# A change to a kernel

A Trainium2 kernel in raw Bass. Each change is traced through the code before it is run; then its result is given, and at the end why.

## The inputs

From the reference program:

~~~python
kernel_name = 'mk_gnn_resnorm_d1_gnn_r16_bf87d7'
_drawn_inputs = setup_inputs
def setup_inputs(seed: int=0):
    np.random.seed(seed)
    _w = jnp.asarray
    def _rec_inputs():
        import jax
        import jax.numpy as jnp
        _gk = jax.random.key(seed)
        x = 0.0002542 + 0.9999 * jax.random.normal(jax.random.fold_in(_gk, 1), (6250, 128), jnp.float32)
        src = jax.random.randint(jax.random.fold_in(_gk, 2), (100000,), 0, 6250, jnp.int32)
        dst = jnp.minimum((6250 * jax.random.uniform(jax.random.fold_in(_gk, 3), (100000,)) ** 2.0).astype(jnp.int32), 99999)
        _o = jnp.argsort(dst, stable=True)
        src = src[_o]
        dst = dst[_o]
        edge_type_4 = jax.random.randint(jax.random.fold_in(_gk, 12), (100000,), 0, 4, jnp.int32)
        return (x, src, dst, edge_type_4)
    x, src, dst, edge_type_4 = _rec_inputs()
    def _L0_gnn_setup():
        import jax, jax.numpy as jnp
        import numpy as np
        N_NODES = 6250
        N_EDGES = 40000
        D = 128
        N_REL = 4
        N_LAYERS = 3
        def _rgcn_conv(x, edge_index, edge_type, W, root, bias):
            src, dst = (edge_index[0], edge_index[1])
            x_src = x[src]
            out = x @ root + bias
            for r in range(N_REL):
                mask = (edge_type == r).astype(x.dtype)
                s = jax.ops.segment_sum(x_src * mask[:, None], dst, num_segments=N_NODES)
                c = jax.ops.segment_sum(mask, dst, num_segments=N_NODES)
                mean = s / jnp.maximum(c, 1.0)[:, None]
                out = out + mean @ W[r]
            return out
        key = jax.random.key(seed)
        k = jax.random.split(key, 6)
        edge_index = jax.random.randint(k[0], (2, N_EDGES), 0, N_NODES, dtype=jnp.int32)
        edge_type = jax.random.randint(k[1], (N_EDGES,), 0, N_REL, dtype=jnp.int32)
        x_init = jax.random.normal(k[2], (N_NODES, D), dtype=jnp.float32)
        scale = 1.0 / np.sqrt(D)
        weights = jax.random.normal(k[3], (N_LAYERS, N_REL, D, D), dtype=jnp.float32) * scale
        roots = jax.random.normal(k[4], (N_LAYERS, D, D), dtype=jnp.float32) * scale
        biases = jax.random.normal(k[5], (N_LAYERS, D), dtype=jnp.float32) * 0.01
        return {'edge_index': edge_index, 'edge_type': edge_type, 'x_init': x_init, 'weights': weights, 'roots': roots, 'biases': biases}
    _L0_gnn_all = _L0_gnn_setup()
    _L0_gnn_in = {k: v for k, v in _L0_gnn_all.items() if k in ('weights', 'roots', 'biases')}
    del _L0_gnn_all
    return {'x': x, 'src': src, 'dst': dst, 'edge_type_4': edge_type_4, 'L0_gnn_weights': _L0_gnn_in['weights'], 'L0_gnn_roots': _L0_gnn_in['roots'], 'L0_gnn_biases': _L0_gnn_in['biases']}
def setup_inputs(seed=0):
    import zlib
    import numpy as np
    out = dict(_drawn_inputs(seed))
    spreads = {}
    factors = {'L0_gnn_biases': 7.639}
    for name, (base, spread) in spreads.items():
        noise = np.random.default_rng([zlib.crc32(name.encode()), seed]).standard_normal(out[name].shape)
        drawn = base * np.exp(spread * noise) if base else spread * noise
        out[name] = jnp.asarray(drawn.astype(out[name].dtype))
    for name, factor in factors.items():
        out[name] = (out[name] * factor).astype(out[name].dtype)
    return out
~~~

## The kernel

This version passes the check below. Parts that the changes do not touch are left out, as marked.

~~~python
import itertools
import math
import numpy as np
import concourse.bass as bass
import concourse.mybir as mybir
from contextlib import ExitStack
F32 = mybir.dt.float32
I32 = mybir.dt.int32
U8 = mybir.dt.uint8
BF16 = mybir.dt.bfloat16
F16 = mybir.dt.float16
F32R = mybir.dt.float32r
ALU = mybir.AluOpType
ACT = mybir.ActivationFunctionType
AX = mybir.AxisListType
P = 128
D = 128
NR = 4
NL = 3
# ... lines 20 to 26 stand in the diff
STRAIGHT = 3
BANK = 4
REACH = 50, 68, 86, 128
STRIDES = 107, 122, 128
LAG, ENDING, BEHIND, SPREAD, TURN, EASE, ROWS = 12.0, 100.0, 20.0, 10.0, 6.0, 4.0, 1.5
CH, PIECE, TAHEAD, LATER = 4, 2, 4, 2
GATHER = 1.36, 1.25
LAST = 10
class Plan:
    def __init__(self, N, E):
        self.N, self.E = N, E
        self.NP = NP = -(-E // RW)
        self.NG = NG = -(-E // 512)
        self.NT = -(-E // P)
        self.NB = NB = -(-N // P)
        node = lambda g: N * (g / NG) ** 2
        self.need = [max(0, int((node(g) - 96) // P)) for g in range(2 * NP)]
        self.win = []
        g = 0
        while len(self.win) < max(WINDOWS):
            h, w = g, len(self.win)
            while h + 1 < NG // 2 and node(h + 1) - node(g) <= SPAN and (w < DENSE or h < g + FOUR):
                h += 1
            if h == g:
                break
            m = (h - g) * 512 * (P if w < DENSE else BUCKET) / N
            c = math.ceil((m + 4.8 * math.sqrt(m)) / P)
            if w >= DENSE and c > 1:
                break
            self.win.append((g, h, c))
            g = h
        self.stride = []
        for a, b, _ in self.win:
            m = node(b) - node(a)
            self.stride.append(min(c for c in STRIDES if c == P or m * (1 + 4.3 / math.sqrt(512 * (b - a))) + 1 <= c))
        self.strides = sorted(set(self.stride))
        self.TH = 4 * g
        self.D = min(DENSE, len(self.win))
        self.NK = -(-N // BUCKET)
        self.parts = [NB if w < self.D else self.NK for w in range(len(self.win))]
        self.slot0, n = [], 0
        self.at, m = [], 0
        for (_, _, c), k in zip(self.win, self.parts):
            self.slot0.append(n)
            self.at.append(m)
            n += c * k
            m += k
        self.NSL, self.WB = n, m
        self.quads = [list(range(a, min(a + 4, self.NK))) for a in range(0, self.NK, 4)]
        self.duos = [list(range(a, min(a + 2, self.NK))) for a in range(0, self.NK, 2)]
        self.W = [min(w, len(self.win)) for w in WINDOWS]
        self.G1 = [self.win[w - 1][1] for w in self.W]
        self.sparse = [list(range(a, NG)) for a in self.G1]
        self.straight = range(self.W[0], self.W[0] + STRAIGHT)
        assert self.straight.stop <= len(self.win)
        self.sparse[0] = list(range(self.win[self.straight.stop - 1][1], NG))
        g = self.sparse[0][0]
        span = [node(h + 1) - node(h) for h in range(2 * NP)]
        self.reach = [min(c for c in REACH if c == P or s * (1 + 5.5 / math.sqrt(512)) + 2 <= c) for s in span]
        self.reach[:g] = [P] * g
        self.reaches = sorted(set(self.reach[g:NG]))
        assert P not in self.reaches
        self.KH = []
        self.most = np.full(2 * NP, 2.0 * FAR, np.float32)
        for w, g in zip(self.W, self.G1):
            last = self.win[w - 1][0]
            k = min(NB, max(int(node(last) + 40) // P + 2, int(node(g) + 40) // P + 1))
            self.most[last] = min(self.most[last], P * (k - 1))
            if g < NG:
                self.most[g] = min(self.most[g], P * k - 1)
            self.KH.append(k)
        self.chunks = [list(range(a, min(a + CH, NB))) for a in range(0, NB, CH)]
        self.pieces = [list(range(a, min(a + PIECE, NB))) for a in range(0, NB, PIECE)]
        self.phases, cur = [], []
        for w, (a, b, _) in enumerate(self.win):
            n = (b - self.win[cur[0]][0]) * 4 if cur else 0
            if cur and (w == self.D or n * self.parts[w] > 110 * NB or len(cur) * self.parts[w] > 256 - self.parts[w]):
                self.phases.append(cur)
                cur = []
            cur.append(w)
        self.phases.append(cur)
        self.binned = [range(self.W[li - 1] if li else 0, self.W[li]) for li in range(NL)]
        self.built = [range(min(b.start, self.D), min(b.stop, self.D)) for b in self.binned]
        self.second = [[(w not in self.binned[li]) and (self.binned[li].start - w) % 2 == 0 for w in range(self.W[li])]
                       for li in range(NL)]
# ... lines 112 to 118 stand in the diff
def constants(N, E):
    pl = Plan(N, E)
    e = np.arange(P, dtype=np.float32)
    return {
        "c_ident": np.eye(P, dtype=np.float32),
        "c_iota": np.tile(e, (P, 1)),
        "c_tri": np.stack([(e[None, :] < e[:, None]), (e[:, None] < e[None, :])], 1).astype(np.float32),
        "c_col": np.stack([N + e, NR * N + e, e, e + P, -e, -(e + P), np.ones(P)], 1).astype(np.float32),
        "c_need": (P * np.array(pl.need, np.float32)).reshape(pl.NP, 2),
        "c_most": np.concatenate([pl.most.reshape(pl.NP, 2), np.array(pl.reach, np.float32).reshape(pl.NP, 2) - 1], 1),
        "c_odd": np.tile(np.concatenate([odd_rows(c, np.float32) for c in pl.reaches]), (P, 1)),
        "c_odd16": np.tile(np.concatenate([odd_rows(NR * c, np.float16) for c in pl.strides]), (P, 1)),
        "c_irep": np.tile(np.repeat(np.arange(max([P] + [c * pl.NB for _, _, c in pl.win]), dtype=np.float16), 4), (P, 1)),
    }
def schedule(pl, R, first, spare):
    land = 2.5
    NPC = len(pl.pieces)
    NX = -(-pl.NB // 4)
    layers = []
    def cost(li, it):
        if it[0] == "X":
            return 0.0, 0.7, 0.7
        if it[0] == "P":
            c, k = pl.win[it[1]][2], pl.parts[it[1]]
            return 4 * (0.12 + c * 0.04), 1.1 + 4 * (0.07 + c * k / 960), 0.8 + 0.2 * c
        if it[0] == "C":
            c, m = pl.win[it[1]][2], len(pl.pieces[it[2]])
            if it[1] in pl.built[li]:
                return m * (0.44 + 0.22 * c), 0.44 * m * c, 1.0 * m
            return m * 0.44, 0.0, 0.4 * m
        if it[0] == "T":
            return 0.3, 0.0, 0.0
        if it[0] in "BD":
            m, half = len(pl.duos[it[2]]), pl.shared[li]
            return (0.23 if it[0] == "B" else 0.46) * m, (0.45 if half else 0.36) * m, (0.3 if half else 0.44) * m
        return {"N": (0.0, 2.0, 0.0), "M": (0.0, 0.0, 0.0), "F": (0.0, 0.7, 0.0), "G": (0.9, 0.6, 0.0)}[it[0]]
    for li in range(NL):
        W, KH, sparse = pl.W[li], pl.KH[li], pl.sparse[li]
        NS = len(sparse)
        ntile = [min(4, pl.NT - 4 * g) for g in sparse]
        gather = GATHER[li > 0]
        start = START_PE if li == 0 else 0.0
        pe = dve = act = start
        pool = START_POOL if li == 0 else 0.0
        arrive, eaten, items = [], [], []
        dense = []
        bins = lambda w: [("P", w, g) for g in range(pl.win[w][0], pl.win[w][1])]
        xs = [("X", li, b) for b in range(NX)]
        if 0 in pl.binned[li]:
            for n, it in enumerate(bins(0)):
                dense.append(it)
# ... lines 170 to 177 stand in the diff
            for k in range(NPC):
                if li and w == 0 and k % 2 == 0:
                    dense.append(("X", li, k // 2))
                dense.append(("C", w, k))
                if k == 6 and w:
                    dense.append(("G", w - 1))
                while nxt and (many - len(nxt)) * (NPC - 6) < many * (k + 1):
                    dense.append(nxt.pop(0))
                if k == NPC - 4:
                    dense.append(("M", w))
                    if w + 1 in pl.binned[li]:
                        dense.append(("N", w + 1))
                if k == NPC - 2 and w + 1 == pl.D and w + 1 < W:
                    dense.append(("T", w + 1, 0))
            dense.append(("F", w))
        ND = len(pl.duos)
        for w in range(pl.D, W):
            nxt = bins(w + 1) if w + 1 in pl.binned[li] else []
            many = len(nxt)
            for k in range(ND):
                if k % 2 == 0 and k // 2 + 1 < len(pl.quads):
                    dense.append(("T", w, k // 2 + 1))
                elif k == ND - 1 and w + 1 < W:
                    dense.append(("T", w + 1, 0))
                dense.append(("B", w, k))
                if k:
                    dense.append(("D", w, k - 1))
                if k == 3:
                    dense.append(("G", w - 1))
                while nxt and (many - len(nxt)) * (ND - 4) < many * (k + 1):
                    dense.append(nxt.pop(0))
                if k == ND - 3:
                    dense.append(("M", w))
                    if w + 1 in pl.binned[li]:
                        dense.append(("N", w + 1))
            dense += [("D", w, ND - 1), ("F", w)]
        dense.append(("G", W - 1))
        pace = max(1.0, (pool + sum(ntile) * gather - start - ENDING) / sum(max(cost(li, it)) for it in dense))
        due = start
        done, late = KH, list(range(KH))
        after = [min([c for c in range(1, W) if pl.need[pl.win[c][0]] > k], default=W) for k in late]
        ready, row_at = [], 0.0
        batch, batches, added = [], [], [0, 0]
        log = [(-1e9, 0)]
        if li == 0:
            items.append(("A", tuple(("Z", w) for w in pl.straight)))
        def summed(it):
            nonlocal batch
            if not batch and len(batches) > 1:
                flush()
            items.append(it)
            batch.append((it, pe))
            if len(batch) >= (BANK if NS - len(eaten) > LAST else 2):
                batches.append(batch)
                batch = []
        def flush():
            b = batches.pop(0)
            items.append(("A", tuple(it for it, _ in b)))
            for it, _ in b:
                added[it[0] == "G"] += 1
            log.append((pe, added[0]))
        def settled():
            m = 0
            while m < len(late) and (added[1] >= after[late[m]] if after[late[m]] < W else added[1] == W and full >= KH):
                m += 1
            return m
        def step_pool():
            nonlocal pool
            n = len(arrive)
            if n >= NS:
                return False
            before = n - R
            if li == 0:
                before = -1 if n < first else n - R
            if before >= len(eaten):
                return False
            pool = max(pool, eaten[before] if before >= 0 else 0.0) + ntile[n] * gather
            arrive.append(pool + land)
            return True
        while True:
# ... lines 258 to 324 left out
            elif nx and (free or nx[0] != "G") and (nx[0] != "C" or li or n >= min(spare, NS)) and (n == NS or (nx[0] == "X" and not li) or due <= pe):
# ... lines 326 to 330 left out
                if nx[0] == "F" and nx[1] + 1 < min(W, pl.D) and not pl.second[li][nx[1]] and not pl.second[li][nx[1] + 1]:
# ... lines 332 to 336 left out
            elif n < NS or dense:
# ... lines 338 to 342 left out
                elif not step_pool():
                    assert nx
# ... lines 345 to 353 left out
def rgcn_kernel(nc, x, src, dst, typ, weights, roots, biases, c_ident, c_iota, c_tri, c_col, c_need,
                c_most, c_odd, c_odd16, c_irep, out):
    N, E = x.shape[0], src.shape[0]
    pl = Plan(N, E)
# ... lines 358 to 360 left out
    NK = NR * N
# ... lines 362 to 375 left out
    W = len(pl.win)
    NCH, NPC = len(pl.chunks), len(pl.pieces)
# ... lines 378 to 381 left out
    wbase = [sum(pl.W[:li]) for li in range(NL)]
# ... lines 383 to 387 left out
    assert set(pl.stride[:pl.D]) == {pl.stride[0]}
    DN, NKB, NQD, ND = pl.D, pl.NK, len(pl.quads), len(pl.duos)
    CUT = 4 * pl.win[DN - 1][1]
# ... lines 391 to 410 left out
    for li, items in enumerate(layers):
        for n, it in enumerate(items):
# ... lines 413 to 420 left out
            elif it[0] == "C" and it[1] in pl.built[li]:
# ... lines 422 to 451 left out
    for li, items in enumerate(layers):
# ... lines 453 to 455 left out
    piece_no, chunk_no = {}, {}
    for li, items in enumerate(layers):
        for it in items:
            if it[0] == "C":
                piece_no[li, it] = len(piece_no)
                chunk_no.setdefault((li, it[1], it[2] // 2), len(chunk_no))
    cbase = [sum(1 for l, _ in piece_no if l < li) for li in range(NL)]
# ... lines 463 to 465 left out
    f_no = {(li, ("F", w)): wbase[li] + w for li in range(NL) for w in range(pl.W[li])}
    pairs, first_of, of_block, last_of = [], {}, {}, {}
    for li, it in ((li, it) for li, items in enumerate(layers) for it in items):
        if it[0] == "C" and it[1] in pl.built[li]:
            _, w, k = it
            first_of[it] = len(pairs)
            for i in pl.pieces[k]:
                of_block[w, i] = len(pairs)
                pairs += [(w, i, j) for j in range(pl.win[w][2])]
            first_of[it, "end"] = last_of[w] = len(pairs)
    batch_of, batches = {}, []
    for v, (w, _, _) in enumerate(pairs):
        if not batches or len(batches[-1]) == 4 or pairs[batches[-1][0]][0] != w:
            batches.append([])
        batch_of[v] = (len(batches) - 1, len(batches[-1]))
        batches[-1].append(v)
    ctx = ExitStack()
    with ctx:
        sb = lambda name, shape, dt=F32: ctx.enter_context(nc.sbuf_tensor(name, shape, dt))
        ps = lambda name, shape: ctx.enter_context(nc.psum_tensor(name, shape, F32))
        sem = lambda name: ctx.enter_context(nc.semaphore(name))
        ctx.enter_context(nc.allow_non_contiguous_dma("the biases and the rows' edges, one element a partition"))
        Y = [nc.dram_tensor(f"ytab{i}", [NK, D], F32).ap() for i in range(2)]
        h_dram = [x] + [nc.dram_tensor(f"hrows{li}", [N, D], F32).ap() for li in range(1, NL)]
        acc_dram = nc.dram_tensor("acc_dram", [(NB + 1) * P, D], F32).ap()
        NC = -(-(NK + P) // P)
        cnt_dram = nc.dram_tensor("cnt_dram", [NC * P, 1], F32).ap()
        w_dram = [nc.dram_tensor(f"w_dram{w}", [NR, pl.stride[w]], F32).ap() for w in range(W)]
        small_counts = [w > 0 and pl.win[w][2] <= 2 for w in range(DN)]
        a_dram = [nc.dram_tensor(f"a_dram{w}", [P, NB * KD], U8 if small_counts[w] else F16).ap() for w in range(DN)]
        kept = [g for g in range(NG) if g >= min(pl.G1[1:])]
        s_dram = {g: nc.dram_tensor(f"s_dram{g}", [P, 4 * (pl.reach[g] + 1)], F32).ap() for g in kept}
        stores, loads = {}, {}
        for n, (li, g) in enumerate(sgroups):
            if li == 0 and g in s_dram:
                stores[n] = 16 * (1 + sum(m % NS == n % NS for m in stores))
            if li:
                loads[n] = 16 * (1 + sum(m % NS == n % NS for m in loads))
        ident, iota = sb("ident", [P, P]), sb("iota", [P, P])
        dumpc = sb("dumpc", [P, 7])
        ident16 = sb("ident16", [P, P], F16)
        rows3 = lambda z, n: z.rearrange("p (a c) -> p a c", a=3)[:, :, 0:(n + 1) // 3]
        run3 = lambda z: z.rearrange("p (a c) -> p a c", a=3)
        odd_f, odd_h = sb("odd_f", [P, sum(c + 4 for c in pl.reaches)]), sb("odd_h", [P, sum(NR * c + 4 for c in pl.strides)], F16)
        key_at = [sum(NR * c + 4 for c in pl.strides[:j]) for j in range(len(pl.strides))]
        keys_of = {c: rows3(odd_h[:, o:o + NR * c + 4], NR * c) for o, c in zip(key_at, pl.strides)}
        odd_at = [sum(c + 4 for c in pl.reaches[:j]) for j in range(len(pl.reaches))]
        odd_of = {c: rows3(odd_f[:, o:o + c + 4], c) for o, c in zip(odd_at, pl.reaches)}
        irep = sb("irep", [P, 4 * max([P] + width)], F16)
        need_t, most_t = sb("need_t", [NP, 2]), sb("most_t", [NP, 4])
        ends = sb("ends", [NP, 2, 2, 2])
        cin = sb("cin", [NP, 2, 2])
        chk = sb("chk", [NP, 8])
        viol = sb("viol", [P, 4])
        basew = sb("basew", [P, W + 1])
        starts = [g for g, _, _ in pl.win] + [pl.win[-1][1]]
        cfirst = sb("cfirst", [NP, 2, NR])
        cfi = sb("cfi", [NP, 3, 2, 2], I32)
        cf4 = sb("cf4", [NR, 2, NP])
        delta, most_w, over_by = sb("delta", [P, W]), sb("most_w", [P, W]), sb("over_by", [P, W])
        flag_i = sb("flag_i", [1, 1], I32)
        flagf = sb("flagf", [1, 2])
        brow = sb("brow", [1, 2, NP], I32)
        idxc = sb("idxc", [P, NT4], I32)
        relc, wc = sb("relc", [P, NT4]), sb("wc", [P, NT4])
        val0, val1 = sb("val0", [P, TH], F16), sb("val1", [P, TH])
        colc = sb("colc", [P, TH], F16)
        place = sb("place", [P, 2, TH], F16)
        B = sb("node", [P, NW])
        wt = sb("wt", [P, NL, NR, D])
        rt = sb("rt", [P, NL, D])
        bt = sb("bt", [P, NL])
        ring = sb("ring", [P, R * 512])
        slot_size = [4 * P if b in XS else 4 * (max(pl.reaches) + 1) for b in range(NS)]
        slot_at = [sum(slot_size[:b]) for b in range(NS + 1)]
        S = sb("S", [P, slot_at[NS]])
        flat = lambda a, b: S[:, slot_at[a]:slot_at[b]]
        tri = flat(2, 5)[:, NT4:NT4 + 2 * P].rearrange("p (a c) -> p a c", a=2)
        lower, upper = tri[:, 0, :], tri[:, 1, :]
# ... lines 545 to 556 stand in the diff
        recr, reck = sb("recr", [P, NSL], F16), sb("reck", [P, NSL])
        WB = pl.WB
        OH = max(NO * (KD + 2) // 2 + NQ * 2 * P, 2 * 2 * 4 * P)
        PBW = 8 * P + 12 * max(width)
        vsize = max(NR * P + OH + NPB * PBW // 2, 4 * WB + 4 * TH + 4 * (NP + 2) + TH // 2)
        with nc.sbuf_tensor("V", [P, vsize], F32) as V:
            pass
        sb("V_products", [P, NR * P])
        oT = sb("oT", [P, 2, 2, 4 * P], F32R)
        sb("V_rest", [P, vsize - NR * P - 2 * 2 * 4 * P])
        cap, tot, offs, adj = (V[:, i * WB:(i + 1) * WB] for i in range(4))
        blk, tmpi, tmp2 = (V[:, 4 * WB + i * TH:4 * WB + (i + 1) * TH].bitcast(I32) for i in range(3))
        relw = V[:, 4 * WB + 3 * TH:4 * WB + 4 * TH]
        rowt = V[0:2, 4 * WB + 4 * TH:4 * WB + 4 * TH + 4 * (NP + 2)].rearrange("r (a b c) -> r a b c", a=2, b=2)
        blk16 = V[:, 4 * WB + 4 * TH + 4 * (NP + 2):4 * WB + 4 * TH + 4 * (NP + 2) + TH // 2].bitcast(F16)
        ms = V[:, 0:NR * P]
        vfree = 4 * WB + 4 * TH + 4 * (NP + 2) + TH // 2
        in_v = (NR * P + OH + NPB * PBW // 2 - vfree) // P
        in_s = 4 * len(XS)
        in_w = in_s + in_v
        ohk = V[:, NR * P:NR * P + NO * (KD + 2) // 2].bitcast(F16).rearrange("p (v c) -> p v c", v=NO)[:, :, 0:KD + 1]
        ohs = V[:, NR * P + OH - NQ * 2 * P:NR * P + OH].bitcast(F16).rearrange("p (b c i) -> p b c i", b=NQ, i=4)
        by4 = lambda z: z.rearrange("p (c i) -> p c i", i=4)
        pb = V[:, NR * P + OH:NR * P + OH + NPB * PBW // 2].bitcast(F16).rearrange("p (v c) -> p v c", v=NPB)
        pbp = lambda v: by4(pb[:, v, 0:4 * P])
        pbn = lambda v: by4(pb[:, v, 4 * P:8 * P])
        pbc = lambda v, n: by4(pb[:, v, 8 * P:8 * P + 8 * n])
        pbe = lambda v, n: by4(pb[:, v, 8 * P + 8 * max(width):8 * P + 8 * max(width) + 4 * n])
        st = sb("st", [P, 4, 6])
        mv = sb("mv", [P, 4, 2])
        sd = sb("sd", [P, 4])
        rs = sb("rs", [P, 4])
        relmax = st[0:NP, 0, 0:2]
        epst = sb("epst", [P, 1])
        zx = yst[:, :, 0:NR * D].rearrange("p s (j f) -> p s j f", f=D)
        scn = pl.SCN
        RX = RW + 2
        early = 10 * RX + (scn + 1) // 2
        room = early + P + 2 * (NP + 2)
        KX = [NR * pl.stride[w] for w in pl.straight]
        tail_at, OX = room + NB * P, max(KX) + 2
        with nc.sbuf_tensor("rows", [P, tail_at + NOX * OX], F32) as U:
            pass
        okx = [U[:, tail_at + b * OX:tail_at + (b + 1) * OX] for b in range(NOX)]
        xe = [flat(s, s + 1)[:, 0:k] for s, k in zip(XS, KX)]
        xn = U[:, room:room + NB * P].rearrange("p (k f) -> p k f", f=D)
        onesf = U[:, early:early + P]
        carry = U[0:2, early + P:early + P + 2 * (NP + 2)].rearrange("r (a c) -> r a c", a=2)
        row = lambda i, dt=F32: U[0:NP, i * RX:i * RX + RW].bitcast(dt)
        a_src, a_typ, a_idx, a_dstf, a_rel = row(0, I32), row(1, I32), row(3), row(4), row(5)
        a_dstx = U[0:NP, 2 * RX:3 * RX].bitcast(I32)
        a_dst = a_dstx[:, 1:RW + 1]
        odd, upper2, own, vB, vA = row(0, I32), row(1, I32), row(7), row(8), row(9)
        T0, T1, T2 = row(3), row(4), row(5)
        mine, high, low, a_w = row(5, I32), row(8, I32), row(9, I32), row(6)
        sc = U[:, 10 * RX:10 * RX + (scn + 1) // 2].bitcast(F16)
        m16 = U[:, 6 * RX:6 * RX + (scn + 1) // 2].bitcast(F16)
        mask0 = ring[:, 0:(scn + 1) // 2].bitcast(F16)
        brep = U[:, 3 * RX:3 * RX + (scn + 1) // 2].bitcast(F16)
        rep_of = lambda i: brep[:, 0:pl.span[i] * pl.parts[pl.phases[i][0]]].rearrange("p (b t) -> p b t", t=pl.span[i])
        xs = sb("xs", [P, 2, NB, D], F32R)
        with nc.sbuf_tensor("afull", [P, AF, PIECE, KD], F32R) as afull:
            pass
        gs = sb("gs", [P, 2, 2 * 2 * D], F32R)
        okb = sb("okb", [P, 6, NR * P + 2], F32R)
        over = 2 * 4 * D + 6 * (NR * P + 2)
        if over < AF * PIECE * KD:
            sb("afull_rest", [P, AF * PIECE * KD - over])
        over = max(over, AF * PIECE * KD)
        aring = sb("aring", [P, AS, CH, KD], F16)
        def counts(w, s):
            if small_counts[w]:
                return aring[:, s].rearrange("p i c -> p (i c)").bitcast(U8)[:, 0:CH * KD].rearrange("p (i c) -> p i c", c=KD)
            return aring[:, s]
        rest = tail_at + NOX * OX - (2 * NB * P + over + AS * CH * KD // 2)
        if rest > 0:
            sb("rest", [P, rest])
        psGR, psRB = ps("psGR", [P, 512]), ps("psRB", [P, 512])
        psG, psR = psGR[:, 0:P], psRB[:, 0:P]
# ... lines 636 to 640 left out
        assert RW == 1024
# ... lines 642 to 647 left out
        def x_row(j):
# ... lines 649 to 652 left out
            if j < in_t:
                l, r = divmod(j - in_w, NR + 1)
                return wt[:, 1 + l, r, :] if r < NR else rt[:, 1 + l, :]
# ... lines 656 to 658 left out
        names = ("s_e0 s_e1 s_e2 s_k0 s_k1 s_c s_x0 s_x1 s_x2 s_b s_w0 s_w1 s_fill s_idx s_dst s_tot s_prod s_end s_car s_aw s_vio "
                 "s_tp s_tev s_fl s_small s_sm s_st s_xt s_pb s_pc s_pv s_pu "
                 "s_ym s_rm s_yev s_rev s_tA s_tV s_S s_pe s_acc s_fin s_sq s_sd s_no s_v2 s_v3 "
                 "s_mask s_copy s_rep s_bd s_oh s_dn s_fd s_fp s_wd s_mb s_xa s_cv tSP tPE tACT tDVE tPOOL gd gp s_xw s_n1 "
# ... lines 663 to 729 left out
        def sync_engine(e):
# ... lines 731 to 755 left out
            assert n2 == N_E2
# ... lines 757 to 761 left out
            e.dma_start(wt[:, 1:3].rearrange("i l r o -> i (l r) o"), weights[1:3].rearrange("l r i o -> i (l r) o")).then_inc(q["s_w1"], 16)
# ... lines 763 to 788 left out
        def sp_fast(e):
            last_piece = {cc: piece_no[li, ("C", w, min(2 * k + 1, NPC - 1))] for (li, w, k), cc in chunk_no.items()}
            def load_chunk(li, w, k):
                cc = chunk_no[li, w, k]
                if cc >= AS:
                    e.wait_ge(q["s_cv"], last_piece[cc - AS] + 1)
# ... lines 795 to 815 left out
            for li, items in enumerate(layers):
                order = [(w, k) for w in range(min(pl.W[li], DN)) if w not in pl.built[li] for k in range(NCH)]
# ... lines 818 to 856 left out
                for it in items:
# ... lines 858 to 889 left out
                    elif it[0] == "C":
# ... lines 891 to 893 left out
                        if w in pl.built[li] and piece_no[li, it] == last_piece[cc]:
                            e.wait_ge(q["s_cv"], last_piece[cc] + 1)
                            e.dma_start(a_view(w, k), counts(w, cc % AS)[:, 0:len(pl.chunks[k]), :]).then_inc(s_as[cc % AS], 16)
                        while li and order and last_piece[chunk_no[li, 0, 0] + loaded - AS] <= piece_no[li, it] + TAHEAD:
# ... lines 898 to 975 left out
        def pe_block(e, li, k):
# ... lines 977 to 986 left out
            e.matmul(y_bank(li, k)[0:bw[k], :], h, wt[:, li].rearrange("i r o -> i (r o)"),
# ... lines 988 to 1037 left out
        def tensor_engine(e):
# ... lines 1039 to 1089 left out
            assert NPH == 4
# ... lines 1091 to 1125 left out
        def pe_turned(e, v):
            e.wait_ge(q["s_xe"], v + 1)
            for r in range(NR):
                c = pl.stride[pl.straight[v]]
                last = e.matmul(psRB[:, v * P:v * P + c], wt[:, 0, r, :], xe[v][:, r * c:(r + 1) * c], start=(r == 0), stop=(r == NR - 1))
            last.then_inc(q["s_xg"], 1)
        def pe_fast(e):
# ... lines 1133 to 1136 left out
            for li, items in enumerate(layers):
                for pos, it in enumerate(items):
# ... lines 1139 to 1161 left out
                    elif it[0] == "C":
# ... lines 1163 to 1169 left out
                    elif it[0] == "G":
# ... lines 1171 to 1173 left out
                        for r in range(NR):
                            c = pl.stride[it[1]]
                            last = e.matmul(o, wt[:, li, r, :], ms[:, r * c:(r + 1) * c], start=(r == 0), stop=(r == NR - 1))
# ... lines 1177 to 1185 left out
        def pe_bins(e, w, g):
            a, b, _ = pl.win[w]
            n, v = width[w], g % NPB
            if g == a and w:
                e.wait_ge(q["s_n1"], w)
                li = [li for li in range(NL) if w in pl.binned[li]][0]
                taken = [v for v in range(pl.W[li]) if pl.second[li][v]]
# ... lines 1193 to 1204 left out
        def pe_chunk(e, li, it):
            _, w, kc = it
            cc = piece_no[li, it]
# ... lines 1208 to 1215 left out
            built = w in pl.built[li]
            bank = banks_of(li, w)
            def dense(slot, i, t_at, ends):
                m = bw[i]
                a = afull[0:m, slot, i % PIECE, :]
                if built:
# ... lines 1222 to 1226 left out
            if not built:
                e.wait_ge(q["s_cv"], cc + 1)
# ... lines 1229 to 1242 left out
            while kc == NPC - 1 and behind:
# ... lines 1244 to 1306 left out
        def scalar_engine(e):
            e.dma_start(ident[:], c_ident).then_inc(q["s_c"], 16)
            e.dma_start(xn[:, 0:nxt0, :], x[0:nxt0 * P, :].rearrange("(k p) f -> p k f", p=P)).then_inc(q["s_x0"], 16)
            e.dma_start(wt[:, 0], weights[0].rearrange("r i o -> i r o")).then_inc(q["s_w0"], 16)
# ... lines 1311 to 1356 left out
            assert fresh == [2, 3] and len(pl.phases) == 4
# ... lines 1358 to 1375 left out
        def act_fast(e):
# ... lines 1377 to 1398 left out
            for li, items in enumerate(layers):
                order = [it for it in items if it[0] == "C"]
                turned = set()
                def turn(it):
                    if it in turned or it[1] in pl.built[li]:
                        return
                    turned.add(it)
                    n, cc, m = piece_no[li, it], chunk_no[li, it[1], it[2] // 2], len(pl.pieces[it[2]])
# ... lines 1407 to 1411 left out
                    e.activation(afull[:, n % AF, 0:m, :], counts(it[1], cc % AS)[:, o:o + m, :], ACT.Copy).then_inc(q["s_cv"], 1)
# ... lines 1413 to 1423 left out
                for pos, it in enumerate(items):
                    if held and (it[0] in "ELXFPBY" or widened >= LATER or (it[0] == "C" and it[1] in pl.built[li])):
# ... lines 1426 to 1452 left out
                    elif it[0] == "F" and it[1] + 1 == DN and it[1] + 1 < pl.W[li]:
                        if not by_dve(*spread):
                            e.wait_ge(q["s_dn"], piece_no[li, ("C", it[1], NPC - 1)] + 1)
                            apart(*spread)
                        spread = None
                    elif it[0] == "C" and it[1] not in pl.built[li]:
                        n = it[1] * NPC + it[2]
# ... lines 1460 to 1462 left out
                    elif it[0] == "C" and it[1] in pl.built[li]:
                        _, w, kc = it
                        n, cc = piece_no[li, it], chunk_no[li, w, kc // 2]
# ... lines 1466 to 1478 left out
                        e.activation(counts(w, cc % AS)[:, half:half + m, :], afull[:, n % AF, 0:m, :], ACT.Copy).then_inc(q["s_cv"], 1)
# ... lines 1480 to 1495 left out
        def vector_engine(e):
# ... lines 1497 to 1573 left out
            def rank_scan(i):
# ... lines 1575 to 1580 left out
                if i == 0:
                    e.tensor_copy(basew[:], psGR[:, 400:400 + W + 1])
# ... lines 1583 to 1615 left out
            def records():
# ... lines 1617 to 1624 left out
                link(e.tensor_tensor(delta[:], basew[:, 1:W + 1], basew[:, 0:W], ALU.subtract))
# ... lines 1626 to 1628 left out
                for c, ws in itertools.groupby(range(W), lambda w: pl.stride[w]):
# ... lines 1630 to 1749 left out
        def dve_fast(e):
# ... lines 1751 to 1799 left out
            built = [0]
            def onehots(upto):
                while built[0] < min(upto, len(pairs)):
                    v = built[0]
# ... lines 1804 to 1817 left out
                    built[0] += 1
            def ahead(li, pos):
                for it in layers[li][pos:]:
                    if it[0] == "C":
                        if it[1] in pl.built[li]:
# ... lines 1823 to 1855 left out
            def take(w):
                n, o = width[w], pl.slot0[w] * 1
                e.wait_ge(q["s_pu"], pl.win[w][1])
                e.tensor_scalar(recr[:, o:o + n], psB[:, 0:n], -1.0, None, ALU.add)
                e.tensor_scalar(reck[:, o:o + n], psB[:, n:2 * n], -1.0, None, ALU.add)
                g = starts[w + 1]
                link(e.tensor_scalar(cnt[:], iota[0:NR, :], delta[0:NR, w:w + 1], cf4[:, g % 2, g // 2:g // 2 + 1],
                                     ALU.is_equal, ALU.mult))
                g = starts[w]
                link(e.tensor_tensor(cnt[:, 0:1], cnt[:, 0:1], cf4[:, g % 2, g // 2:g // 2 + 1], ALU.max))
                link(e.scalar_tensor_tensor(cnt[:], psB[0:NR, 3 * P:4 * P], 1.0, cnt[:], ALU.max, ALU.max))
                link(e.reciprocal(weights_of(w), cnt[:]))
                e.sem_inc(q["s_n1"], 1)
            def compare(li, it):
                n, m = quad_no[li, it[1], it[2]], len(pl.quads[it[2]])
                e.wait_ge(q["s_bt"], n + 1)
                slot_free(e, n)
                for b in range(2):
                    last = e.tensor_scalar(oT[:, n % 2, b, 0:m * P], tbank(t_of[li, it])[:, 0:m * P], dumpc[:, 2 + b:3 + b], None,
                                           ALU.is_equal)
                last.then_inc(q["s_ot"], 1)
            duos = [(w, k) for _, w, k in duo_no]
            def keys(n):
                w, k = duos[n]
                if n > 2:
                    e.wait_ge(q["s_bdn"], n - 2)
                for j, b in enumerate(pl.duos[k]):
                    at = pl.slot0[w] + b
                    c = pl.stride[w]
                    last = e.tensor_scalar(run3(okb[:, n % 3 * 2 + j, 0:NR * c + 1]), keys_of[c], reck[:, at:at + 1], None, ALU.is_equal)
                last.then_inc(q["s_ok"], 1)
            for n in range(SHEAD):
                build(n)
            y_stored(e, 0)
            e.wait_ge(q["s_xpe"], in_w)
            bins(0)
            lb, pending, spread = 0, None, None
            for li, items in enumerate(layers):
                for pos, it in enumerate(items):
                    if pending and it[0] != "C":
                        last_stage2(*pending)
                        pending = None
                    if it[0] == "S":
                        n = sbase[li] + it[1]
                        if n + SHEAD < sbase[1]:
                            build(n + SHEAD)
                        ahead(li, pos)
                    elif it[0] == "A":
                        add(li, it[1])
                    elif it[0] == "P":
                        if it[2] + 1 < pl.G1[-1]:
                            bins(it[2] + 1)
                        ahead(li, pos)
                    elif it[0] == "N":
                        take(it[1])
                    elif it[0] == "C" and it[1] in pl.built[li]:
                        onehots(first_of[it, "end"])
                    elif it[0] == "R":
                        k = it[1]
                        e.wait_ge(q["s_acc"], added(li, pos))
                        b = B[:, P * k:P * k + bw[k]]
                        e.tensor_scalar(b, b, 0.0, None, ALU.max).then_inc(q["s_xt"], 1)
                    elif it[0] == "X":
                        parts = x_parts(e, it)
                        e.wait_ge(q["s_xa"], x_no[it] + 1)
                        for o, s_in in parts:
                            last = e.tensor_tensor(o(1), s_in, o(0), ALU.subtract)
                        last.then_inc(q["s_xw"], 1)
                    elif it[0] == "F":
                        w = it[1]
                        f = f_no[li, it]
                        ahead(li, pos)
                        if w < DN:
                            e.wait_ge(q["s_dn"], piece_no[li, ("C", w, NPC - 1)] + 1)
                        else:
                            e.wait_ge(q["s_bdn"], duo_no[li, w, ND - 1] + 1)
                        e.wait_ge(q["s_mb"], 16 * (f + 1))
                        o = ms[:, 0:NR * pl.stride[w]]
                        e.tensor_tensor(o, banks_of(li, w)[:, 0:NR * pl.stride[w]], o, ALU.mult).then_inc(q["s_fd"], 1)
                        if w + 1 == DN and w + 1 < pl.W[li]:
                            if by_dve(*spread):
                                compare(*spread)
                            spread = None
                            keys(duo_no[li, DN, 0])
                    elif it[0] == "T":
                        spread = li, it
                    elif it[0] == "B":
                        _, w, k = it
                        if k + 1 < ND or w + 1 < pl.W[li]:
                            keys(duo_no[li, w, k] + 1)
                        if spread:
                            if by_dve(*spread):
                                compare(*spread)
                            spread = None
                    elif it[0] == "L":
                        last_stage(lb, it)
                        pending = (lb, it)
                        lb += 1
            if pending:
                last_stage2(*pending)
        steps = []
        def step(who, fn, dma=False):
            steps.append((who, fn, dma))
        def loop(n, body):
            outer = list(steps)
            steps.clear()
            body()
            inner = list(steps)
            steps[:] = outer
            steps.append(("loop", n, inner))
            assert inner[0][0] == "DVE"
            step("DVE", lambda e, i: e.memset(g_junk, 0.0))
        g_idx, g_sidx = (cinvr[:, 0, 8 + c:9 + c].bitcast(I32) for c in range(2))
        g_cols = cinvr[:, 0, 0:7]
        g_key, g_pri, g_mul, g_f, g_t, g_w, g_junk = (g_cols[0:1 if c == 6 else P, c:c + 1] for c in range(7))
        g_m, g_ml, g_kb = (flat(0, 1)[:, c * P:(c + 1) * P] for c in range(3))
        g_x, g_comb = (flat(1, 2)[:, c * P:(c + 1) * P] for c in range(2))
        keyc = relc
        def dve(fn):
            step("DVE", fn)
        def equal_keys(limit, dump):
            dve(lambda e, i: e.tensor_scalar(g_kb, iota[:], 0.0, g_key, ALU.mult, ALU.add))
            step("PE", lambda e, i: e.transpose(psT[1][:, 0:P], g_kb, ident[:]))
            dve(lambda e, i: e.tensor_scalar(g_m, psT[1][:, 0:P], g_key, None, ALU.is_equal))
            dve(lambda e, i: e.tensor_tensor(g_ml, g_m, lower, ALU.mult))
            dve(lambda e, i: e.tensor_reduce(g_pri, g_ml, AX.X, ALU.add))
            dve(lambda e, i: e.tensor_scalar(g_f, g_pri, 0.0, None, ALU.is_equal))
            dve(lambda e, i: e.scalar_tensor_tensor(g_f, g_key, float(limit), g_f, ALU.is_lt, ALU.mult))
            dve(lambda e, i: e.scalar_tensor_tensor(g_t, g_key, dumpc[:, dump:dump + 1], g_f, ALU.subtract, ALU.mult))
            dve(lambda e, i: e.tensor_tensor(g_sidx, g_t, dumpc[:, dump:dump + 1], ALU.add))
        def count_tile():
            dve(lambda e, i: e.tensor_copy(g_key, keyc[:, bass.ds(i, 1)]))
            equal_keys(NK, 1)
            dve(lambda e, i: e.tensor_reduce(g_mul, g_m, AX.X, ALU.add))
            step("POOL", lambda e, i: e.indirect_dma_start(
                cnt_dram, bass.IndirectOffsetOnAxis(ap=g_sidx, axis=0), g_mul, None,
                compute_op=ALU.add), True)
        def weigh_tile():
            dve(lambda e, i: e.tensor_copy(g_key, keyc[:, bass.ds(i, 1)]))
            dve(lambda e, i: e.tensor_scalar(g_idx, g_key, float(NK - 1), None, ALU.min))
            step("POOL", lambda e, i: e.indirect_dma_start(
                g_mul, None, cnt_dram, bass.IndirectOffsetOnAxis(ap=g_idx, axis=0)), True)
            dve(lambda e, i: e.tensor_scalar(g_mul, g_mul, 1.0, None, ALU.max))
            dve(lambda e, i: e.reciprocal(g_mul, g_mul))
            dve(lambda e, i: e.scalar_tensor_tensor(g_mul, g_key, float(NK), g_mul, ALU.is_lt, ALU.mult))
            dve(lambda e, i: e.tensor_copy(wc[:, bass.ds(i, 1)], g_mul))
        def sum_tile(li):
            dve(lambda e, i: e.tensor_copy(g_idx, idxc[:, bass.ds(i, 1)]))
            dve(lambda e, i: e.tensor_copy(g_key, dstc[:, bass.ds(i, 1)]))
            dve(lambda e, i: e.tensor_copy(g_w, wc[:, bass.ds(i, 1)]))
            step("POOL", lambda e, i: e.indirect_dma_start(
                g_x, None, Y[li % 2], bass.IndirectOffsetOnAxis(ap=g_idx, axis=0)), True)
            dve(lambda e, i: e.tensor_scalar(g_x, g_x, g_w, None, ALU.mult))
            equal_keys(N, 0)
            step("PE", lambda e, i: e.matmul(psG, g_m, g_x, start=True, stop=True))
            dve(lambda e, i: e.tensor_copy(g_comb, psG))
            step("POOL", lambda e, i: e.indirect_dma_start(
                acc_dram, bass.IndirectOffsetOnAxis(ap=g_sidx, axis=0), g_comb, None,
                compute_op=ALU.add), True)
        def general_steps():
            acc3 = acc_dram.rearrange("(k p) f -> p k f", p=P)
            big = U[:, 0:NB * P].rearrange("p (k f) -> p k f", f=D)
            dve(lambda e, i: e.memset(U[:, 0:NB * P], 0.0))
            step("SP", lambda e, i: e.dma_start(cnt_dram.rearrange("(p c) a -> p (c a)", p=P), U[:, 0:NC]), True)
            dve(lambda e, i: e.tensor_scalar(U[:, NB * P:NB * P + NT4].bitcast(I32), idxc[:], NR - 1, None, ALU.bitwise_and))
            dve(lambda e, i: e.scalar_tensor_tensor(keyc[:], dstc[:], float(NR), U[:, NB * P:NB * P + NT4].bitcast(I32), ALU.mult, ALU.add))
            loop(NT, count_tile)
            loop(NT, weigh_tile)
            for li in range(NL):
# ... lines 2025 to 2029 left out
                for k in range(NB):
# ... lines 2031 to 2034 left out
                    if li < 2:
                        ln = li + 1
                        dve(lambda e, i, blk=blk: e.tensor_scalar(blk, blk, 0.0, None, ALU.max))
                        step("PE", lambda e, i, blk=blk, w=w, ln=ln: e.matmul(
                            psY[0][0:w, :], blk, wt[:, ln].rearrange("i r o -> i (r o)"), start=True, stop=True))
# ... lines 2040 to 2099 left out
                e.sem_inc(token["DVE"], 1)
# ... lines 2101 to 2122 left out
~~~

## The check

Each version is built for the chip and then run in the instruction-level simulator with its race detector on. The run must end, and the outputs must be finite and agree with the reference within bounds. A version can fail by a data race, a semaphore race, a deadlock, NaN or inf, wrong values, a read of memory that it has not written, or a refusal by the build. The simulator fills memory that was never written with NaN and refuses most reads of bytes that still belong to an earlier tile. The race detector takes semaphore waits and drains, with what follows from them, as order. Queue order serves between TensorE's matmuls and transposes, except in the row-tile case below; on another engine it does not order a compute instruction's write after an earlier compute instruction's read, whatever the distance. It also counts as data races, when nothing orders them, two engines on one PSUM bank and 32-partition quadrant, reads included; two matmuls from different row tiles of one tiling mode into one bank and quadrant; and two Pool instructions in which different Q7 cores both read or both write the same 16 partitions, the cores being counted from each operand's start partition. A wait on an engine's compute instruction covers its earlier compute instructions. Most reads of SBUF or PSUM bytes last written under another tensor's name are refused, padding included.

## Change 1, to the kernel above

~~~diff
--- before.py
+++ after.py
@@ -20,7 +20,7 @@
 RW = 1024
 FAR = 1000000
 EPS = 1e-5
-WINDOWS = (5, 13, 15)
+WINDOWS = (7, 14, 15)
 DENSE, FOUR, BUCKET = 5, 4, 256
 SPAN = 116
 START_PE, START_POOL = 185.0, 90.0
@@ -112,7 +112,6 @@
         self.shared = [len(b) > 2 for b in self.binned]
         self.span = [4 * (self.win[p[-1]][1] - self.win[p[0]][0]) for p in self.phases]
         self.SCN = max(n * self.parts[p[0]] for n, p in zip(self.span, self.phases))
-        assert self.W[0] <= self.D
 def odd_rows(n, kind):
     w = (n + 1) // 3
     return np.pad(np.arange(n + 1, dtype=kind).reshape(3, w), ((0, 0), (0, 1))).ravel()
@@ -170,8 +169,6 @@
                 if n % 2 and xs:
                     dense.append(xs.pop(0))
             dense += xs + [("N", 0)]
-        for w in range(pl.D, W):
-            assert li
         for w in range(min(W, pl.D)):
             nxt = bins(w + 1) if w + 1 in pl.binned[li] else []
             many = len(nxt)
@@ -545,12 +542,13 @@
         dstc = flat(2, 5)[:, 0:NT4]
         yst = sb("yst", [P, YS, (NR + 1) * D])
         tmask = sb("tmask", [P, TH, NR], F16)
-        cinvr = sb("cinvr", [P, -(-DN // 3), P])
-        quarter = lambda w: 32 * (w % 3 if w < DN else (w - DN) % 3)
-        assert W - DN <= 3 * NR
+        cinvr = sb("cinvr", [P, -(-pl.W[0] // 3), P])
+        quarter = lambda w: 32 * (w % 3)
+        NCI = 3 * -(-pl.W[0] // 3)
+        assert W - NCI <= 3 * NR
         def weights_of(w):
             a = quarter(w)
-            return cinvr[a:a + NR, w // 3, :] if w < DN else wt[a:a + NR, 0, (w - DN) // 3, :]
+            return cinvr[a:a + NR, w // 3, :] if w < NCI else wt[a:a + NR, 0, (w - NCI) // 3, :]
         cnt = sb("cnt", [NR, P])
         xidx = sb("xidx", [P, NXT], I32)
         nkey, nwc = sb("nkey", [P, NXT]), sb("nwc", [P, NXT])
~~~

### Trace

1. The diff, in order.
 - `WINDOWS` goes from (5, 13, 15) to (7, 14, 15). It moves `W`, `G1`, `sparse`, `straight`, `binned`, `second`, `KH`, `kept` and `reach`.
 - `assert self.W[0] <= self.D` is removed.
 - The `assert li` over windows D..W in `schedule` is removed, so layer 0 may hold "T", "B" and "D" items.
 - `cinvr` gets `-(-pl.W[0] // 3)` = 3 rows of P, up from 2. `quarter` becomes `32 * (w % 3)`. `NCI` = 9 replaces DN as the split in `weights_of`.

2. The windows, by hand. NG = 196 and node(g) = 0.1627 g². The ends come out as 26, 37, 45, 52, 58 (dense), then 62, 66, 70, 74, 78, 82, 86, 90, 93, 96. `G1` goes from [58, 90, 96] to [66, 93, 96]. `straight` becomes 7, 8, 9 and ends at group 78. Bucket windows need c = 1: m = 2048·256/6250 = 83.9, and 83.9 + 44 = 127.9, so the ceiling is 1. All 15 windows exist, and `self.straight.stop` = 10 holds.

3. Strides. Windows 7 and 8 give 97.9 and 103.6, hence 107. Window 9 gives 98.9·1.095 + 1 = 109.3, hence 122. Does a straight window of 122 fit? `KX` = 428, 428, 488. `xe` takes 488 of a slot of `4 * P` = 512. `pe_turned` writes `psRB[:, v * P:v * P + c]` and ends at 256 + 122 = 378 of 512, inside one 2 KiB bank, which is the matmul limit that the Trainium skill's PSUM page gives. `run3` needs NR·c + 1 to divide by 3: 489 = 3·163. `OX` becomes 490, and 489 columns fit. These shapes close.

4. The weights. Windows 0..8 go to `cinvr[a:a+NR, w // 3, :]` with rows 0..2, inside the new size; window 8 is at partition 64, row 2. Windows 9..14 go to `wt[a:a+NR, 0, (w - 9) // 3, :]`, rows 0 and 1. No two windows share a (quarter, row) pair. `W - NCI` = 6 against 12. The start partitions are 0, 32 and 64.

5. Does any weight land in `wt[:, 0]` while layer 0 still needs it? Layer 0 reads `wt[:, li, r, :]` in "G" and `wt[:, 0, r, :]` in `pe_turned`. `take(w)` runs for windows of `binned[li]`; layer 0 has 0..6, all in `cinvr`. That is what the larger `cinvr` is for: under the old rule, windows 5 and 6 would have overwritten `wt[:, 0]` before layer 0's last "G". The first write to `wt[:, 0]` is `take(9)`, well into layer 1, after layer 0's ("G", 6). Closed.

6. The fallback uses `g_cols = cinvr[:, 0, 0:7]` and columns 8 and 9 of row 0, which remain in bounds.

7. Layer 0's new items. For w = 4: bins(5) are spread over the pieces, ("M", 4) and ("N", 5) come at k = NPC − 4 = 21, and ("T", 5, 0) at k = 23. ("F", 4) follows, then windows 5 and 6 with `bins(6)` and ("N", 6) in window 5. ("N", 5) precedes ("T", 5, 0), and ("N", 6) at ND − 3 precedes ("T", 6, 0) at ND − 1. So `recr` and `reck` are written by `take` before use in item order.

8. `oT` lies over V's `ohk` and `ohs`. Layer 0 now writes `oT` after built windows. Does a one-hot still in use get overwritten? On VectorE `compare(*spread)` comes in "F" only after `e.wait_ge(q["s_dn"], piece_no[li, ("C", w, NPC - 1)] + 1)`. In "F", if `apart` falls to ScalarE there, it waits on the same count first. The built windows end at 4, so all pairs are consumed by TensorE's last piece, and `onehots` is capped at `len(pairs)`. Bins of window 6 use `pb`, which starts at NR·P + OH, and OH is at least 2·2·4·P, so `oT` ends before it. Closed.

9. `gs` and `okb` lie over `afull`. In a built window ScalarE also copies `afull` to `counts` with `then_inc(q["s_cv"], 1)`, and TensorE waits for `s_cv` only `if not built`. So `s_dn` need not cover the copy of the very last piece. Earlier copies are covered if the last piece's fill is issued behind them on ScalarE. The last piece is number 124 (NPC = 25, NB = 49) with one block, 488 words. `keys(0)` writes `okb[0:2]`, words 1024 to 2051. The copy sits at slot 124 % AF. For AF = 4 that is words 0..487, outside `okb`'s first pair but inside `gs`. AF and the deferral through `held` are left out; a race here is possible but not shown. A "B" or "F" item forces `held` out first (`it[0] in "ELXFPBY"`), and the later ScalarE work that TensorE waits for would cover the copy.

10. PSUM. ("T", 5, 0) is now transposed while built pieces 23 and 24 still use the build banks. `tbank` and the build bank waits are left out. The deferred `spread` keeps that bank until "F". Nothing printed shows an overlap.

11. `second`. Layer 1 becomes w = 1, 3, 5; layer 2 becomes the even w below 14, so w = 0 uses the second bank. Its earlier reader is `take(13)` in layer 1, before F(13). The window before the first binned one (6, then 13) is not second, so its bank stays apart from the bins; the parity is kept by construction. `taken` in `pe_bins` follows the same table. Layer 2 already had bucket windows as second, such as 11.

12. `shared` is [True, True, False] as before (7, 7, 1 against 5, 8, 2). The phases depend on `win`, `parts`, NB and D, none of which the change moves, so `len(pl.phases) == 4` is unmoved.

13. Space: `cinvr` grows by 512 bytes a partition, and `rows` by 60 words times NOX. The total cannot be formed from the printed lines. Layer 0's gathers shrink from group 70 to 78 at the start; `kept` shrinks to g >= 93, and `sparse[0]` covers it.

14. Weighing. The riskiest new access is `okb`/`gs` over `afull` right after built windows; the `s_dn` wait in "F" and ScalarE's queue progress close most of it, the final copy excepted. The `tbank` use beside the build banks is second. No printed line gives a certain fault, and the `weights_of` rework matches exactly what longer layer 0 needs. The forecast is a pass, with a data race as the main alternative.

Verdict before the run: it passes the check (chance of passing: 56 in 100).

### Result

The version failed with a data race.

~~~text
RaceCondition: Single-core race (core 0)
WRITE(okb) without proper synchronization with prior op READ(afull) which is Activation instruction #936, but this WRITE is only synchronized with Activation instructions through #935.
Prior Instruction I-22827 : ACT Activation wait:S[s_tA]>=258 out=[dt.uint8@aring_set+3904:[[11712, 128], [1, 488]]] in=[dt.float32r@afull_set+3904:[[5856, 128], [1, 488]], 0, 1, 0] func=ActivationFunctionType.Copy  update:S[s_cv]++1
Current Instruction I-30422 : DVE TensorScalarPtr out=[dt.float32r@okb_set+2570:[[3084, 128], [1, 429]]] in=[dt.float16@odd_h_set:[[1440, 128], [144, 3], [1, 143]], dt.float32@reck_set+397:[[642, 128], [1, 1]]] op0=AluOpType.is_equal reverse0=False op1=AluOpType.bypass reverse1=False apply_transpose=False is_tensor_scalar_addr=False is_scalar_tensor_tensor=False is_tensor_tensor_scan=False negate_second_output=False  update:S[s_ok]++1
~~~

## Trying a fix

Step 9 left this copy open: `afull_set+3904` is slot 4 of six, 124 % 6, read by Activation #936. `okb_set+2570` is `okb[:, 5]`, words 3594 to 4022, from `keys(2)`. The `s_dn` wait reaches only #935. VectorE must also wait for that copy's `s_cv`.

~~~diff
--- before.py
+++ after.py
@@ -1935,4 +1935,5 @@
                                 compare(*spread)
                             spread = None
+                            e.wait_ge(q["s_cv"], piece_no[li, ("C", w, NPC - 1)] + 1)
                             keys(duo_no[li, DN, 0])
                     elif it[0] == "T":
~~~

The wait for 125 in layer 0 precedes every `okb` write there. ScalarE emits the copy before "F" and needs nothing VectorE issues after it, so a deadlock is unlikely. No space changes. The main risk is a second fault behind this one, likely in left-out lines: layer 1's `afull` fills over layer 0's `okb` and `gs`, or the `tbank` waits. A pass is somewhat favoured. Chance of passing: 62 in 100.

The patched version passed the check.

The pass confirms that a VectorE wait on the last copy's `s_cv` cures the race; it was not run on a chip. The wait stands before `keys(0)`, though only `keys(2)` reaches the copy's words, so `keys(0)` and `keys(1)` give up overlap with that copy. After unbuilt windows it adds no order, since TensorE already waits for `s_cv`. The forecast's worries about layer 1 and `tbank`, a guess at left-out lines, did not show.

## Why change 1 failed

The rule is that a wait covers only what its increments follow. `s_dn` follows TensorE's use of a piece, and TensorE waits for `s_cv` only `if not built`. Behind a built window, then, `s_dn` says nothing of the last copy to `counts`. `keys` adds no cover: its `if n > 2` skips the `s_bdn` wait for the first three duos.

The kernel before the change was protected because layer 0 had only five windows. `keys` first ran in layer 1, where window 4 is not built and `s_dn` follows an `s_cv` wait.

The Trainium skill's architecture page calls unsynced concurrent access a real hazard. An early write would corrupt counts reused by later layers (not run).

The trace in hindsight. Step 9 reached the place but let it go. It wrote "so `s_dn` need not cover the copy of the very last piece", then traced only `keys(0)` and `okb[0:2]`. The "B" branch calls `keys(duo_no[li, w, k] + 1)`, so `keys(1)` and `keys(2)` fill the other four of the six pieces of `okb` with no further wait inside `keys`. The step tried four slots for `afull`, which put the conflict in `gs`; with six, the copy lies clear of `gs`.

It then leaned on ScalarE's `held` rule and later ScalarE work "that TensorE waits for". Pushing a copy out on ScalarE's queue gives VectorE no order; that needs a wait by VectorE itself or through TensorE, and no such wait was quoted. Step 14 repeated this as "ScalarE's queue progress" while excepting the final copy, which is the one that raced. The printed `if not built`, the "F" wait on `s_dn` rather than `s_cv` and the `over` sum put the suspicion above a mere alternative.

To carry over. When a change moves a phase directly behind another whose buffer it overlays, list every access to that buffer on each engine. For every overlay slot, not only the first, require an order that puts the accesses to its words before its first write.
